# A change to a kernel

A Trainium2 kernel in raw Bass. Each change is traced through the code before it is run; then its result is given, and at the end why.

## The inputs

From the reference program:

~~~python
kernel_name = 'mk_seq_postln_d1_jaxref_r8_15bff9'
_drawn_inputs = setup_inputs
def setup_inputs(seed: int=0):
    np.random.seed(seed)
    _w = jnp.asarray
    def _L0_attn_setup():
        import jax, jax.numpy as jnp
        import numpy as np
        B, S, E, H = (2, 256, 128, 16)
        D = E // H
        key = jax.random.key(seed)
        k1, k2, k3 = jax.random.split(key, 3)
        x = jax.random.normal(k1, (B, S, E), dtype=jnp.float32)
        lim_qkv = np.sqrt(6.0 / (E + 3 * E)).astype(np.float32)
        lim_out = np.sqrt(6.0 / (E + E)).astype(np.float32)
        w_qkv = jax.random.uniform(k2, (E, 3 * E), jnp.float32, -lim_qkv, lim_qkv)
        w_out = jax.random.uniform(k3, (E, E), jnp.float32, -lim_out, lim_out)
        return {'x': x, 'w_qkv': w_qkv, 'w_out': w_out}
    _L0_attn_in = _L0_attn_setup()
    def _L0_ffn_setup():
        import jax, jax.numpy as jnp
        import numpy as np
        B, S = (4, 256)
        D_MODEL, D_FF, N_EXPERTS, TOP_K = (128, 512, 8, 2)
        T = B * S
        CAPACITY_FACTOR, MIN_CAP = (1.25, 4)
        CAP = max(int(CAPACITY_FACTOR * (T * TOP_K / N_EXPERTS)), MIN_CAP)
        key = jax.random.key(seed)
        ks = jax.random.split(key, 6)
        def w(k, shape, fan):
            return jax.random.normal(k, shape, jnp.float32) * fan ** (-0.5)
        return {'x': jax.random.normal(ks[0], (B, S, D_MODEL), jnp.float32), 'Wr': w(ks[1], (D_MODEL, N_EXPERTS), D_MODEL), 'W1': w(ks[2], (N_EXPERTS, D_MODEL, D_FF), D_MODEL), 'b1': jnp.zeros((N_EXPERTS, D_FF), jnp.float32), 'W2': w(ks[3], (N_EXPERTS, D_FF, D_MODEL), D_FF), 'b2': jnp.zeros((N_EXPERTS, D_MODEL), jnp.float32), 'fw1': w(ks[4], (D_MODEL, D_FF), D_MODEL), 'fb1': jnp.zeros((D_FF,), jnp.float32), 'fw2': w(ks[5], (D_FF, D_MODEL), D_FF), 'fb2': jnp.zeros((D_MODEL,), jnp.float32)}
    _L0_ffn_in = _L0_ffn_setup()
    _d = {'L0_attn_x': _L0_attn_in['x'], 'L0_attn_w_qkv': _L0_attn_in['w_qkv'], 'L0_attn_w_out': _L0_attn_in['w_out'], 'L0_ffn_Wr': _L0_ffn_in['Wr'], 'L0_ffn_W1': _L0_ffn_in['W1'], 'L0_ffn_b1': _L0_ffn_in['b1'], 'L0_ffn_W2': _L0_ffn_in['W2'], 'L0_ffn_b2': _L0_ffn_in['b2'], 'L0_ffn_fw1': _L0_ffn_in['fw1'], 'L0_ffn_fb1': _L0_ffn_in['fb1'], 'L0_ffn_fw2': _L0_ffn_in['fw2'], 'L0_ffn_fb2': _L0_ffn_in['fb2']}
    _x0 = _d['L0_attn_x']
    _d['L0_attn_x'] = jax.random.normal(jax.random.fold_in(jax.random.key(seed), 1), (16, 512, 128), dtype=_x0.dtype)
    del _x0
    return _d
def setup_inputs(seed=0):
    import zlib
    import numpy as np
    out = dict(_drawn_inputs(seed))
    spreads = {'L0_ffn_b1': (0.0, 0.46),
     'L0_ffn_b2': (0.0, 0.316),
     'L0_ffn_fb1': (0.0, 0.1),
     'L0_ffn_fb2': (0.0, 0.1)}
    factors = {}
    for name, (base, spread) in spreads.items():
        noise = np.random.default_rng([zlib.crc32(name.encode()), seed]).standard_normal(out[name].shape)
        drawn = base * np.exp(spread * noise) if base else spread * noise
        out[name] = jnp.asarray(drawn.astype(out[name].dtype))
    for name, factor in factors.items():
        out[name] = (out[name] * factor).astype(out[name].dtype)
    return out
~~~

## The kernel

This version passes the check below. Parts that the changes do not touch are left out, as marked.

~~~python
from contextlib import ExitStack
import concourse.bass as bass
from concourse import mybir
F32 = mybir.dt.float32
BF16 = mybir.dt.bfloat16
U32 = mybir.dt.uint32
ALU = mybir.AluOpType
ACT = mybir.ActivationFunctionType
AX = mybir.AxisListType
P = 128
BATCH, S, E = 16, 512, 128
H = 16
D = E // H
ST = S // P
SCALE = 1.0 / float(D) ** 0.5
# ... lines 16 to 22 left out
GROUP = 4
NG = H // GROUP
VW = 32
# ... lines 26 to 32 left out
UNITS = NG * ST
EPS = 1e-5
def attention(nc, ctx, block, x_dram, wqkv_dram, wout_dram, xT_dram, ident, ident_dram, z, moments, rstd, attn_last, w_r, early_loads, choice_rows, zero):
# ... lines 36 to 39 left out
    def sem(name):
        return ctx.enter_context(nc.semaphore(name))
# ... lines 42 to 65 left out
    minus_half = sb("attn_minus_half", [P, ST], F32)
# ... lines 67 to 122 left out
    def rows_of(parity):
        return slice(RG * parity, RG * parity + RG)
# ... lines 125 to 132 left out
    exp_place = {i: p for p, (kind, i) in enumerate(RING) if kind == "exp"}
    task_place = {i: p for p, (kind, i) in enumerate(RING) if kind == "misc"}
# ... lines 135 to 167 left out
    end = tasks_before(BATCH - 1, UNITS)
    @block.sync
    def _(sp):
        sp.dma_start(w_qkv[:, :], wqkv_dram).then_inc(load_qkv, 16)
        sp.dma_start(ident[:, :], ident_dram).then_inc(load_ident, 16)
        sp.dma_start(w_out[:, :], wout_dram).then_inc(load_out, 16)
        def parts_to_dram(b, c):
            for qk in range(2):
                sp.wait_ge(parts_done, 2 * b + qk + 1)
                by_copy = rows_dram[c, qk].rearrange("n m d h s -> m (d h) n s" if qk == 0 else "m n d h s -> m (d h) n s")
                for copy in range(PARTS):
                    sp.dma_start(by_copy[copy], part[qk][:, :, :]).then_inc(parts_out, 16)
        def stack_load(b, c, half):
            sp.wait_ge(parts_out, 32 * PARTS * (b + 1))
            for qk, (main, tail) in enumerate(((q_main[c], q_tail[c]), (k_main[c], k_tail[c]))):
                src = rows_dram[c, qk].rearrange("n m d h s -> (n m d) h s")
                for parity in range(2):
                    hs = slice(half * HALF + parity * HP, half * HALF + (parity + 1) * HP)
                    ps_ = slice(half * HP, (half + 1) * HP)
                    sp.dma_start(main[rows_of(parity), ps_, :], src[0:RG, hs, :]).then_inc(stack_in[c][half], 16)
                    sp.dma_start(tail[RG * parity:RG * parity + TAIL, ps_, :], src[RG:QK_ROWS, hs, :]
                                 ).then_inc(stack_in[c][half], 16)
        def rows(b, c, half):
            sp.wait_ge(mpart3, 2 * b + half + 1)
            for parity in range(2):
                for n in range(PARTS):
                    row = RG * parity + TAIL + n
                    sp.dma_start(q_tail[c][row:row + 1, half * HP:(half + 1) * HP, :],
                                 max_part[half][HP * ST * parity:HP * ST * (parity + 1), n, :]).then_inc(mrow_in[half], 16)
        for b in (0, 1):
            parts_to_dram(b, b)
            sp.wait_ge(tails_set, 2 * b + 2)
# ... lines 200 to 202 left out
        sp.wait_ge(w_r_zero, 1)
        for dst, src in early_loads:
            sp.dma_start(dst, src).then_inc(early_in, 16)
        def body(b, c):
            sp.dma_start(z[:, b * ST:(b + 1) * ST, 0:E], x_tok[b]).then_inc(load_z[c], 16)
            rows(b, c, 1)
            if b == 0:
                sp.wait_ge(zero_set, 1)
            each = 2 * TILES // BATCH
            sp.dma_start(choice_rows[:, b * each:(b + 1) * each, :], zero[:, :].unsqueeze(1).to_broadcast([P, each, E])
# ... lines 213 to 217 left out
            if b < BATCH - 2:
                sp.wait_ge(scores_b, TILES_B * b + TILES_B // 2)
                stack_load(b + 2, c, 0)
                sp.wait_ge(scores_b, TILES_B * b + TILES_B)
                stack_load(b + 2, c, 1)
        batches(body)
        sp.wait_ge(choice_zeroed, 16 * BATCH)
        sp.wait_ge(early_in, 16 * len(early_loads))
        sp.wait_ge(load_z[1], 8 * BATCH)
    @block.gpsimd
    def _(pool):
# ... lines 229 to 231 left out
        nc.gpsimd.memset(minus_half[:, :], -0.5).then_inc(minus_half_set, 1)
# ... lines 233 to 256 left out
        def root(b):
            ts = slice(b * ST, (b + 1) * ST)
            if b == 0:
                pool.wait_ge(minus_half_set, 1)
            pool.wait_ge(moments_kept, b + 1)
            nc.gpsimd.tensor_tensor(rstd[:, ts], moments[:, ts, 1], minus_half[:, :], ALU.pow).then_inc(rstd_done, 1)
        def sum_z(b, c):
# ... lines 264 to 267 left out
            zb = z[:, b * ST:(b + 1) * ST, 0:E]
            nc.gpsimd.tensor_tensor(z_stage[:, :, :], zb, attn_out[:, :, :], ALU.add).then_inc(z_staged, 1)
            pool.wait_ge(z_staged, b + 1)
            nc.gpsimd.tensor_tensor(zb, zb, attn_out[:, :, :], ALU.add).then_inc(z_kept, 1)
# ... lines 272 to 279 left out
        def body(b, c):
# ... lines 281 to 288 left out
            if b > 0:
                root(b - 1)
        batches(body)
    @block.tensor
    def _(pe):
        def claim(b, place):
# ... lines 295 to 297 left out
            elif kind == "misc":
                pe.wait_ge(misc_rd, tasks_before(of, i) + 1)
            elif (len(RING) * b + place) % RING_BANKS == SPARE_BANK:
# ... lines 301 to 310 left out
        def t_max(b, half, bank):
            pe.wait_ge(max_done, 64 * b + 32 * half + 32)
            nc.tensor.transpose(bank[0:HALF * ST, 0:P], neg_max[half][:, :, :, :].rearrange("p a q t -> p (a q t)"),
                                ident[:, :]).then_inc(misc_wr, 1)
        def t_norm(b, half, bank):
            pe.wait_ge(raw_done, 2 * b + half + 1)
            for t in range(ST):
                last = nc.tensor.transpose(bank[:, t * P:(t + 1) * P], out_raw[half][:, t * P:(t + 1) * P],
# ... lines 319 to 330 left out
        def stacks_ready(b, c, half):
            pe.wait_ge(stack_in[c][half], 64 * (b - c) + 128)
# ... lines 333 to 352 left out
        def pv(b, v_slot, u):
# ... lines 354 to 357 left out
            for j in range(GROUP):
                mm = nc.tensor.matmul(pv_ps[VW * j:VW * (j + 1), :], v_ones[v_slot][:, t, g * GROUP + j, :],
                                      probs[u % 2][:, j, :], start=(u % HALF == 0), stop=(u % HALF == HALF - 1))
            mm.then_inc(pv_done, 1)
        pe.wait_ge(load_qkv, 16)
        for b in (0, 1):
            n = 3 * b
            for i, product in enumerate(("q", "k", "v")[:3 if b == 0 else 2]):
# ... lines 366 to 390 left out
        def side_task(b, c, u, task):
# ... lines 392 to 395 left out
            elif task == "k":
                t_qk(b + 2, c, bank, 1)
            elif task == "v":
                t_v(1 - c, bank)
            elif task == "max0":
                t_max(b + 1, 0, bank)
            elif task == "max1":
                t_max(b, 1, bank)
            elif task == "norm1":
                t_norm(b - 1, 1, bank)
            elif task == "outT":
                t_outT(1 - c, bank)
            elif task == "proj":
# ... lines 409 to 413 left out
        def body(b, c):
            for u in range(UNITS):
# ... lines 416 to 428 left out
                elif b > 0:
# ... lines 430 to 432 left out
        pe.wait_ge(misc_rd, end)
        t_norm(BATCH - 1, 1, spare_bank)
        pe.wait_ge(misc_rd, end + 1)
        t_outT(1, spare_bank)
        pe.wait_ge(misc_rd, end + 2)
        t_proj(spare_bank)
    @block.scalar
    def _(act):
        def exps(b, u, heads):
            if 0 in heads and 16 * b + u >= 2:
                act.wait_ge(pv_done, 16 * b + u - 1)
            for j in heads:
                n = GROUP * u + j
                act.wait_ge(scores_b, TILES_B * b + n + 1)
                nc.scalar.activation(probs[u % 2][:, j, :], exp_bank(b, n), ACT.Exp,
                                     scale=SCALE).then_inc(exp_done, 1)
# ... lines 449 to 465 left out
        def e_max(b, half, count, bank):
            act.wait_ge(misc_wr, count + 1)
            if b >= 1:
                act.wait_ge(mrow_in[half], 96 * b)
            nc.scalar.copy(max_part[half][:, 0, :], bank[0:HALF * ST, 0:P]).then_inc(mpart1, 1)
# ... lines 471 to 478 left out
        def e_raw(b, half, count):
            act.wait_ge(pv_done, UNITS * b + HALF * half + HALF)
            act.wait_ge(misc_wr, count)
            nc.scalar.copy(out_raw[half][:, :], pv_ps[:, :]).then_inc(raw_done, 1)
# ... lines 483 to 495 left out
        def side_copy(b, c, u, task):
# ... lines 497 to 499 left out
            elif task == "k":
                e_whole(b + 2, 1, count, bank)
            elif task == "v":
                e_v(1 - c, count, bank)
            elif task == "max0":
                e_max(b + 1, 0, count, bank)
            elif task == "max1":
                e_max(b, 1, count, bank)
            elif task == "outT":
                e_outT(count, bank)
            elif task == "proj":
                e_z(b - 1, count, bank)
        def body(b, c):
            for u in range(UNITS):
# ... lines 514 to 523 left out
                elif u == 0 and b > 0:
                    e_raw(b - 1, 1, tasks_before(b, 0))
        batches(body)
        e_raw(BATCH - 1, 1, end)
        e_outT(end + 1, spare_bank)
        act.wait_ge(misc_wr, end + 3)
        nc.scalar.copy(attn_last[:, :, :], spare_bank.rearrange("p (t e) -> p t e", t=ST))
    @block.vector
    def _(dve):
# ... lines 533 to 539 left out
        def max_rest1(b, half, bank):
            n = 2 * b + half
            dve.wait_ge(mpart1, n + 1)
            nc.vector.tensor_tensor(max_rest[half][:, 0, :], bank[0:HALF * ST, 0:P], max_part[half][:, 0, :], ALU.subtract
                                    ).then_inc(misc_rd, 1)
        def max_part2(b, half, count):
            dve.wait_ge(misc_rd, count + 1)
            nc.vector.tensor_copy(max_part[half][:, 1, :], max_rest[half][:, 0, :]).then_inc(mpart2, 1)
        def max_part3(b, half):
            dve.wait_ge(mpart2, 2 * b + half + 1)
            nc.vector.tensor_tensor(max_part[half][:, 2, :], max_rest[half][:, 0, :], max_part[half][:, 1, :], ALU.subtract
# ... lines 551 to 557 left out
        def normalise(b, c, half, bank):
            dve.wait_ge(inv_done, 2 * b + half + 1)
            heads = out_tok[c][:, :, half * HALF:(half + 1) * HALF, :].rearrange("p t (s j) d -> p t j s d", s=2)
            for sub in range(2):
                last = nc.vector.tensor_tensor(heads[:, :, :, sub, :], by_head(bank)[:, :, :, sub, 0:D],
                                               inv_den[:, :, :, sub].unsqueeze(3).to_broadcast([P, ST, GROUP, D]), ALU.mult)
            last.then_inc(misc_rd, 1)
        def stats(b, t):
            if t == 0:
                dve.wait_ge(z_staged, b + 1)
            last = nc.vector.bn_stats(tile_stats[:, t, :], z_stage[:, t, :])
# ... lines 569 to 574 left out
        def first_norm(b):
            dve.wait_ge(rstd_done, b + 1)
            dve.wait_ge(z_kept, b + 1)
            for t in range(b * ST, (b + 1) * ST):
                nc.vector.tensor_scalar(z[:, t, 0:E], z[:, t, 0:E], moments[:, t, 0:1], rstd[:, t:t + 1], ALU.subtract, ALU.mult)
        def keep_moments(b):
            dve.wait_ge(aggr_done, b + 1)
            nc.vector.tensor_tensor(moments[:, b * ST:(b + 1) * ST, :], tile_moments[:, :, :], eps_col[:, :, :],
                                    ALU.add).then_inc(moments_kept, 1)
# ... lines 584 to 587 left out
        nc.vector.memset(eps_col[:, :, 1:2], EPS)
# ... lines 589 to 595 left out
        def body(b, c):
            for u in range(UNITS):
# ... lines 598 to 605 left out
                for t in range(ST):
                    if ahead is not None:
                        maximum(ahead[0], ahead[2], u % 2 * 2 + t // 2, t % 2)
                    if task.startswith("norm"):
                        if t == 1:
                            invert(count, task_bank(b, u))
                        elif t == 2 and task == "norm1":
                            normalise(b - 1, 1 - c, 1, task_bank(b, u))
                        elif t == 2:
                            normalise(b, c, 0, task_bank(b, u))
                    if before.startswith("max") and t < 2:
                        mb, half = (b + 1, 0) if before == "max0" else (b, 1)
                        if t == 0:
                            max_part2(mb, half, tasks_before(b, u - 1))
                        else:
                            max_part3(mb, half)
# ... lines 622 to 633 left out
                elif task == "max1":
                    max_rest1(b, 1, task_bank(b, u))
        batches(body)
        invert(end, spare_bank)
        normalise(BATCH - 1, 1, 1, spare_bank)
        first_norm(BATCH - 2)
TILES = BATCH * S // P
CHUNKS = BATCH
WAYS = 4
GROUPS = CHUNKS // WAYS
# ... lines 644 to 651 left out
        rows = min(P - slot % P, (e + 1) * CAP - slot)
        pieces.append((slot // P, slot % P, rows, slot - e * CAP))
        slot += rows
    return pieces
def last_expert(tile):
    return (tile * P + P - 1) // CAP
ONE_HOT = 16
NHOT = 2 * TILES // ONE_HOT
NV = 2
ROW = E + EXP
EARLY = 8
LATE = CHUNKS - EARLY
PIECES = 2 * FC
# ... lines 665 to 674 stand in the diff
NORM_TILES = ST // 2
def feed_forward(nc, ctx, block, w, ident, z, moments, rstd, attn_last, w_r, fw1, fb1, sum_rows, out_dram):
    def sb(name, shape, dt=F32):
        return ctx.enter_context(nc.sbuf_tensor(name, shape, dt))
    def ps(name, shape):
        return ctx.enter_context(nc.psum_tensor(name, shape, F32))
    def sem(name):
        return ctx.enter_context(nc.semaphore(name))
    x1_rows = nc.dram_tensor("x1_rows", [TOK, ROW], F32, kind="Internal").ap()
    fw2 = sb("fw2_sb", [P, FC, E])
    fb2 = sb("fb2_sb", [P, E])
    w1 = sb("w1_sb", [P, EXP, FF])
    w2 = sb("w2_sb", [P, EXP, FC, E])
# ... lines 688 to 700 left out
    x1T = sb("x1T", [P, CHUNKS, S])
# ... lines 702 to 709 left out
    m1, e2, sum8, den, free, keep, over_e, zeros, over, free_new = (sb(f"r1_{i}", [P, TILES]) for i in range(10))
    elig = [sb(f"elig{i}", [P, TILES], BF16) for i in range(2)]
    before = [sb(f"before{i}", [P, TILES], BF16) for i in range(2)]
# ... lines 713 to 729 left out
    stats2 = sb("stats2", [P, TILES, 6])
    shift2 = sb("shift2", [P, TILES])
    second = sb("second", [P, SLOT_TILES])
    dest = sb("dest", [P, SLOT_TILES])
    minus_half = sb("minus_half", [P, 2 * ST])
    result = y_fb
    tr_ps = ps("tr_ps", [P, S])
    logit_ps = ps("logit_ps", [P, S])
    h_ps = ps("h_ps", [P, FC, S])
    y_ps = ps("y_ps", [P, S])
    rank_ps = ps("rank_ps", [P, S])
    hot_ps = rank_ps[:, TILES:TILES + NV * SLOT_TILES]
# ... lines 742 to 747 stand in the diff
    ld_const = sem("ld_const")
    ld_exp = sem("ld_exp")
    consts = sem("consts")
    v = sem("v")
    last_eps = sem("last_eps")
    last_rstd = sem("last_rstd")
    x1_ready = sem("x1_ready")
    w_ready = sem("w_ready")
    x1_out = sem("x1_out")
    tr_wr = sem("tr_wr")
    tr_rd = sem("tr_rd")
    lt_wr = sem("lt_wr")
# ... lines 760 to 765 left out
    y_rd = sem("y_rd")
    elig_done = sem("elig_done")
    rank_wr = sem("rank_wr")
    hi_done = sem("hi_done")
    hot_done = sem("hot_done")
    hot_used = sem("hot_used")
    rows_done = sem("rows_done")
    gather_in = [sem(f"gather_in{t}") for t in range(SLOT_TILES)]
    zc_done = sem("zc_done")
    logit_e = sem("logit_e")
    over_done = sem("over_done")
    sums_added = sem("sums_added")
    weighed = sem("weighed")
# ... lines 779 to 784 stand in the diff
    out_ready = sem("out_ready")
    out_ready2 = sem("out_ready2")
    out_out = sem("out_out")
    def place(k):
        return k if k < EARLY else k + EXP
    x1_view = x1_rows.rearrange("(p n) x -> p n x", n=TILES)
    choice_view = sum_rows[0:2 * TOK, :].rearrange("(p c n) e -> c p n e", c=2, n=TILES)
    out_view = out_dram.rearrange("b (t p) e -> b p t e", p=P)
    N_FB, N_CONST, N_EXP = 2 * 16, 6 * 16, 4 * 16
    def tiles_of(k):
        return slice(k * ST, (k + 1) * ST)
    def loaded(k, c):
        return x1T[:, 2 * (k % RING_LOADS) + c, :].rearrange("p (t e) -> p t e", t=ST)
    @block.sync
    def _(sp):
        for dst, src in ((order[:, :], w["order"]), (upto_f[:, :], w["upto"]), (token_f[:, :, :, :], w["token_no"]),
                         (lo_f[:, :], w["slot_lo"]), (hi_f[:, :], w["slot_hi"]), (spare[:, :], w["spare"])):
            sp.dma_start(dst, src).then_inc(ld_const, 16)
        for dst, src in ((fw2[:, :, :], w["fw2"].rearrange("(c p) n -> p c n", p=P)),
                         (fb2[:, :], w["fb2"].rearrange("(a n) -> a n", a=1).to_broadcast([P, E]))):
            sp.dma_start(dst, src).then_inc(ld_fb, 16)
        for dst, src in ((w1[:, :, :], w["W1"].rearrange("e p n -> p e n")), (b1[:, :, :], w["b1"]),
                         (w2[:, :, :, :].rearrange("p e c n -> p (e c) n"),
                          w["W2"].rearrange("e (c p) n -> p (e c) n", p=P)),
                         (b2[:, :, :].rearrange("p e n -> p (e n)"),
                          w["b2"].rearrange("(a e) n -> a (e n)", a=1).to_broadcast([P, EXP * E]))):
            sp.dma_start(dst, src).then_inc(ld_exp, 16)
        sp.wait_ge(w_ready, 1)
        for k in range(CHUNKS):
            sp.dma_start(x1_view[:, tiles_of(k), :], z[:, tiles_of(k), :]).then_inc(x1_out, 16)
        sp.wait_ge(scatter_out, 16 * SLOT_TILES)
        for k in range(CHUNKS + STORE_LAG):
            if k < CHUNKS:
                if k >= RING_LOADS:
                    sp.wait_ge(sums_added, k - RING_LOADS + 1)
                for c in range(2):
# ... lines 821 to 830 stand in the diff
        pool.wait_ge(consts, 1)
        pool.wait_ge(last_eps, 1)
        last = tiles_of(CHUNKS - 1)
        nc.gpsimd.tensor_tensor(rstd[:, last], moments[:, last, 1], minus_half[:, 0:ST], ALU.pow).then_inc(last_rstd, 1)
        def gather(t):
            pool.indirect_dma_start(out=gathered[:, t, :], out_offset=None, in_=x1_rows,
                                    in_offset=bass.IndirectOffsetOnAxis(ap=from_row[:, t:t + 1], axis=0)
                                    ).then_inc(gather_in[t], 16)
        def scatter(t):
            pool.wait_ge(weighed, last_expert(t) + 1)
            pool.indirect_dma_start(out=sum_rows, out_offset=bass.IndirectOffsetOnAxis(ap=to_row[:, t:t + 1], axis=0),
                                    in_=gathered[:, t, 0:E], in_offset=None).then_inc(scatter_out, 16)
        pool.wait_ge(rows_done, 1)
        pool.wait_ge(x1_out, 16 * CHUNKS)
        for t in range(AHEAD):
            gather(t)
        for t in range(SLOT_TILES):
# ... lines 848 to 870 stand in the diff
            pe.wait_ge(x1_ready, k + 1)
            if k > 1:
                pe.wait_ge(tr_rd, k - 1)
            for t in range(ST):
                mm = nc.tensor.transpose(tr_x[k % 2][:, t * P:(t + 1) * P], z[:, k * ST + t, 0:E], ident[:, :])
            mm.then_inc(tr_wr, 1)
        def router(g):
            pe.wait_ge(tr_rd, g * WAYS + WAYS)
            for j in range(WAYS):
                mm = nc.tensor.matmul(logit_ps[VW * j:VW * (j + 1), :], w_r[:, :], x1T[:, g * WAYS + j, :],
                                      start=True, stop=True)
            mm.then_inc(lt_wr, 1)
        def back(g):
# ... lines 884 to 886 left out
            for t in range(ST):
                mm = nc.tensor.transpose(rank_ps[:, t * P:(t + 1) * P], logitT[:, t * P:(t + 1) * P], ident[:, :])
            mm.then_inc(lg_wr, 1)
# ... lines 890 to 893 left out
        def hots(n):
            pe.wait_ge(hot_done, n + 1)
            for j in range(ONE_HOT):
                mm = nc.tensor.matmul(hot_ps, one_lo[n % 2][:, j, :], one_hi[n % 2][:, j, :, :].rearrange("p v t -> p (v t)"),
                                      start=(n == 0 and j == 0), stop=(n == NHOT - 1 and j == ONE_HOT - 1))
            mm.then_inc(hot_used, 1)
        def layer1(k, f):
            if k > 0:
                pe.wait_ge(h_rd, FC * (place(k) - 1) + f + 1)
            nc.tensor.matmul(h_ps[:, f, :], fw1[:, f * P:(f + 1) * P], x1T[:, k, :], start=True, stop=True).then_inc(h_wr, 1)
        def layer2(k, t):
            bank = y_ps if k < EARLY else y_e[(k - EARLY) % 2]
            if t == 0:
                pe.wait_ge(h_rd, FC * place(k) + FC)
                if k < EARLY:
                    if k > 0:
                        pe.wait_ge(y_rd, k)
                elif k < EARLY + 2:
# ... lines 912 to 921 stand in the diff
            g = (k - WAYS) // WAYS
            if g >= 0 and k % WAYS == 0:
                router(g)
            if g >= 0 and k % WAYS == 2:
                back(g)
        layer1(0, 0)
        router(GROUPS - 1)
        layer1(0, 1)
        back(GROUPS - 1)
        for f in (2, 3):
            layer1(0, f)
        pe.wait_ge(ld_fb, N_FB)
        for k in range(EARLY):
            for piece in range(PIECES):
                if piece >= FC:
                    layer2(k, piece - FC)
                elif k + 1 < EARLY:
# ... lines 939 to 946 left out
        def rows_T(e):
            for tile, _, _, _ in pieces_of(e):
                pe.wait_ge(gather_in[tile], 16)
            if e >= 2:
                pe.wait_ge(tr_rd, CHUNKS + e - 1)
            for tile, first, n, at in pieces_of(e):
                rows = slice(first, first + n)
                mm = nc.tensor.transpose(tr_e[e % 2][:, at:at + n], gathered[rows, tile, 0:E], ident[rows, rows])
            mm.then_inc(tr_wr, 1)
        def expert2(e):
            pe.wait_ge(h_rd, FC * (EARLY + e) + FC)
            if e >= 2:
                pe.wait_ge(weighed, e - 1)
            elif e == 0:
                pe.wait_ge(y_rd, EARLY)
            for t, (_, first, n, at) in enumerate(pieces_of(e)):
                for f in range(FC):
                    mm = nc.tensor.matmul(y_e[e % 2][first:first + n, t * P:(t + 1) * P],
                                          hidden[(EARLY + e) % 2][:, f, at:at + n], w2[:, e, f, :],
                                          start=(f == 0), stop=(f == FC - 1))
            mm.then_inc(y_wr, 1)
        pe.wait_ge(ld_exp, N_EXP)
        rows_T(0)
        for e in range(EXP):
            if e + 1 < EXP:
                rows_T(e + 1)
            pe.wait_ge(tr_rd, CHUNKS + e + 1)
            for f in range(FC):
                pe.wait_ge(h_rd, FC * (EARLY + e - 1) + f + 1)
# ... lines 976 to 980 left out
        for f in range(FC):
            layer1(EARLY, f)
        expert2(EXP - 1)
        for k in range(EARLY, CHUNKS):
            if k + 1 < CHUNKS:
# ... lines 986 to 990 left out
    def _(act):
# ... lines 992 to 997 left out
        def keep_logits(g):
            act.wait_ge(lg_wr, g + 1)
            nc.scalar.copy(logits[:, g * WAYS * ST:(g + 1) * WAYS * ST, :].rearrange("p (j t) e -> p t j e", t=ST),
                           rank_ps[:, :].rearrange("p (t j x) -> p t j x", t=ST, x=VW)[:, :, :, 0:EXP]).then_inc(lg_kept, 1)
        def gelus(at, width, bias, tiles=range(FC)):
            for f in tiles:
# ... lines 1004 to 1006 left out
                nc.scalar.activation(hidden[at % 2][:, f, 0:width], h_ps[:, f, 0:width], ACT.Gelu,
                                     bias=bias[:, f:f + 1]).then_inc(h_rd, 1)
        def keep_y(k):
            act.wait_ge(y_wr, place(k) + 1)
            if k < EARLY:
                nc.scalar.copy(y_fb[:, tiles_of(k), :], y_ps[:, :].rearrange("p (t e) -> p t e", t=ST)).then_inc(y_rd, 1)
                return
            act.wait_ge(over_done, 1)
            for t in range(ST):
                tile = k * ST + t
                ins = nc.scalar.activation(y_fb[:, tile, :], y_e[(k - EARLY) % 2][:, t * P:(t + 1) * P], ACT.Identity,
                                           scale=over[:, tile:tile + 1])
            ins.then_inc(y_rd, 1)
        for k in range(CHUNKS):
# ... lines 1021 to 1029 left out
        for k in range(1, EARLY):
# ... lines 1031 to 1033 left out
                nc.scalar.activation(cand[:, :, :], zc[:, :, :], ACT.Exp).then_inc(logit_e, 1)
                nc.scalar.activation(e2[:, :], e2[:, :], ACT.Exp).then_inc(logit_e, 1)
            keep_y(k - 1)
        keep_y(EARLY - 1)
        def keep_T(e):
            act.wait_ge(tr_wr, CHUNKS + e + 1)
            if e >= 2:
                act.wait_ge(h_wr, FC * (EARLY + e - 2) + FC)
            nc.scalar.copy(gatheredT[:, e % 2, :, :].rearrange("p t e -> p (t e)")[:, 0:CAP],
                           tr_e[e % 2][:, 0:CAP]).then_inc(tr_rd, 1)
        act.wait_ge(ld_exp, N_EXP)
        keep_T(0)
        for e in range(EXP):
# ... lines 1047 to 1052 stand in the diff
            for tile in range(k * ST, k * ST + NORM_TILES):
                last = nc.scalar.activation(result[:, tile, :], z[:, tile, 0:E], ACT.Identity,
                                            scale=rstd[:, tile:tile + 1], bias=shift2[:, tile:tile + 1])
            last.then_inc(out_ready, 1)
        gelus(place(EARLY), S, fb1)
        for k in range(EARLY + 1, CHUNKS):
            gelus(place(k), S, fb1)
            keep_y(k - 1)
# ... lines 1061 to 1069 stand in the diff
        def step(ins):
            done[0] += 1
            ins.then_inc(v, 1)
            dve.wait_ge(v, done[0])
        def each(col, tiles=TILES):
            return col.unsqueeze(2).to_broadcast([P, tiles, EXP])
        vec = nc.vector
        dve.sem_inc(x1_ready, CHUNKS - 1)
        last = tiles_of(CHUNKS - 1)
        step(vec.tensor_tensor(z[:, last, 0:E], z[:, last, 0:E], attn_last[:, :, :], ALU.add))
        for t in range(ST):
            ins = vec.bn_stats(stats1[:, t, :], z[:, last.start + t, 0:E])
        step(ins)
        for t in range(ST):
            ins = vec.bn_aggr(moments[:, last.start + t, :], stats1[:, t, :])
        step(ins)
        vec.tensor_scalar(moments[:, last, 1], moments[:, last, 1], EPS, None, ALU.add).then_inc(last_eps, 1)
        dve.wait_ge(ld_const, N_CONST)
        vec.tensor_scalar(upto_less[:, :], upto_f[:, :], -1.0, None, ALU.add)
# ... lines 1089 to 1095 left out
        for tile in range(last.start, last.stop):
            ins = vec.tensor_scalar(z[:, tile, 0:E], z[:, tile, 0:E], moments[:, tile, 0:1], rstd[:, tile:tile + 1],
                                    ALU.subtract, ALU.mult)
        ins.then_inc(x1_ready, 1)
        n_g = TILES // GROUPS
        wide = order[:, :].unsqueeze(1).to_broadcast([P, n_g, EXP])
        for g in range(GROUPS):
            ts = slice(g * n_g, (g + 1) * n_g)
            dve.wait_ge(lg_kept, g + 1)
            step(vec.tensor_reduce(m1[:, ts], logits[:, ts, :], AX.X, ALU.max))
            step(vec.tensor_tensor(zc[:, ts, :], logits[:, ts, :], each(m1[:, ts], n_g), ALU.subtract))
            step(vec.tensor_scalar(zc[:, ts, :], zc[:, ts, :], -104.0, None, ALU.max))
            step(vec.scalar_tensor_tensor(cand[:, ts, :], zc[:, ts, :], 0.0, wide, ALU.is_equal, ALU.mult))
            step(vec.tensor_reduce(m1[:, ts], cand[:, ts, :], AX.X, ALU.max))
            step(vec.tensor_tensor(oh1[:, ts, :], cand[:, ts, :], each(m1[:, ts], n_g), ALU.is_equal))
            step(vec.scalar_tensor_tensor(slot_of[:, ts, :], oh1[:, ts, :], -1000.0, zc[:, ts, :], ALU.mult, ALU.add))
            step(vec.tensor_reduce(e2[:, ts], slot_of[:, ts, :], AX.X, ALU.max))
            step(vec.tensor_tensor(cand[:, ts, :], slot_of[:, ts, :], each(e2[:, ts], n_g), ALU.is_equal))
            step(vec.tensor_tensor(cand[:, ts, :], cand[:, ts, :], wide, ALU.mult))
            step(vec.tensor_reduce(m1[:, ts], cand[:, ts, :], AX.X, ALU.max))
            step(vec.tensor_tensor(oh2[:, ts, :], cand[:, ts, :], each(m1[:, ts], n_g), ALU.is_equal))
            step(vec.tensor_tensor(assign[:, ts, :], oh1[:, ts, :], oh2[:, ts, :], ALU.add))
        dve.sem_inc(zc_done, 1)
        def slots_of(e):
            step(vec.tensor_tensor(keep[:, :], elig[e % 2][:, :], over_e[:, :], ALU.subtract))
            vec.scalar_tensor_tensor(slot_of[:, :, e], rank_bank(e), float(e * CAP), keep[:, :], ALU.add, ALU.mult)
        for e in range(EXP):
            step(vec.tensor_tensor(elig[e % 2][:, :], assign[:, :, e], free[:, :], ALU.mult))
            vec.tensor_tensor_scan(before[e % 2][:, :], elig[e % 2][:, :], zeros[:, :], 0.0, ALU.add, ALU.add
# ... lines 1125 to 1127 left out
            if e == 3:
                dve.wait_ge(logit_e, 2)
                step(vec.tensor_reduce(sum8[:, :], cand[:, :, :], AX.X, ALU.add))
                step(vec.reciprocal(score[:, 0, :], sum8[:, :]))
            elif e == 4:
                step(vec.tensor_tensor(score[:, 1, :], score[:, 0, :], e2[:, :], ALU.mult))
                step(vec.tensor_tensor(den[:, :], score[:, 0, :], score[:, 1, :], ALU.add))
                step(vec.tensor_scalar(den[:, :], den[:, :], 1e-9, None, ALU.max))
            elif e == 5:
                step(vec.reciprocal(den[:, :], den[:, :]))
                step(vec.tensor_tensor(score[:, :, :], score[:, :, :], den[:, :].unsqueeze(1).to_broadcast([P, 2, TILES]),
                                       ALU.mult))
            elif e == 6:
                vec.tensor_tensor(dense[:, :, :], oh1[:, :, :], each(score[:, 0, :]), ALU.mult)
            elif e == 7:
                step(vec.tensor_tensor(zc[:, :, :], oh2[:, :, :], each(score[:, 1, :]), ALU.mult))
            dve.wait_ge(rank_wr, e + 1)
            step(vec.scalar_tensor_tensor(over_e[:, :], rank_bank(e), float(CAP), elig[e % 2][:, :], ALU.is_gt, ALU.mult))
            step(vec.tensor_tensor(free[:, :], free[:, :], over_e[:, :], ALU.subtract))
        slots_of(EXP - 1)
        vec.tensor_scalar(over[:, :], free[:, :], -1.0, 1.0, ALU.mult, ALU.add).then_inc(over_done, 1)
        dve.wait_ge(over_done, 1)
        vec.tensor_reduce(slot_c[:, 0, :], slot_of[:, :, :], AX.X, ALU.max)
        step(vec.tensor_reduce(slot_c[:, 1, :], slot_of[:, :, :], AX.X, ALU.add))
        step(vec.tensor_tensor(slot_c[:, 1, :], slot_c[:, 1, :], slot_c[:, 0, :], ALU.subtract))
        step(vec.tensor_scalar(slot_c[:, :, :], slot_c[:, :, :], float(P - 1), None, ALU.add))
# ... lines 1154 to 1158 left out
        for n in range(NHOT):
            c, t0 = n // (NHOT // 2), n % (NHOT // 2) * ONE_HOT
            ts = slice(t0, t0 + ONE_HOT)
            if n >= 2:
                dve.wait_ge(hot_used, n - 1)
            hi = hi_c[:, c, ts].unsqueeze(2).to_broadcast([P, ONE_HOT, SLOT_TILES])
            lo = lo_c[:, c, ts].unsqueeze(2).to_broadcast([P, ONE_HOT, P])
# ... lines 1166 to 1169 left out
            vec.tensor_tensor(one_hi[n % 2][:, :, :, :], is_hi[n % 2][:, :, :].unsqueeze(2).to_broadcast([P, ONE_HOT, NV, SLOT_TILES]),
                              token_b[:, c, ts, :].unsqueeze(3).to_broadcast([P, ONE_HOT, NV, SLOT_TILES]), ALU.mult
                              ).then_inc(hot_done, 1)
            if n == 0:
                step(vec.tensor_tensor(dense[:, :, :], dense[:, :, :], zc[:, :, :], ALU.add))
                vec.tensor_tensor(z[:, :, E:ROW], dense[:, :, :], each(free[:, :]), ALU.mult).then_inc(w_ready, 1)
        dve.wait_ge(hot_used, NHOT)
        step(vec.tensor_copy(found[:, :, :], hot_ps.rearrange("p (v t) -> p v t", v=NV)))
        vec.scalar_tensor_tensor(miss[:, :], found[:, 0, :], 0.0, spare[:, :], ALU.is_equal, ALU.mult)
        vec.scalar_tensor_tensor(dest[:, :], found[:, 1, :], float(2 * TILES), found[:, 0, :], ALU.mult, ALU.add)
        vec.scalar_tensor_tensor(row_f[:, :], found[:, 1, :], float(TILES), found[:, 0, :], ALU.mult, ALU.add)
        step(vec.tensor_scalar(second[:, :], found[:, 0, :], float(TILES), float(-TILES), ALU.is_gt, ALU.mult))
        vec.scalar_tensor_tensor(to_f[:, :], dest[:, :], -1.0, miss[:, :], ALU.add, ALU.add)
        step(vec.scalar_tensor_tensor(from_f[:, :], row_f[:, :], -1.0, second[:, :], ALU.add, ALU.add))
# ... lines 1184 to 1186 left out
        def add_over(k, addend):
            for tile in range(k * ST, (k + 1) * ST):
                ins = vec.scalar_tensor_tensor(z[:, tile, 0:E], addend(tile), over[:, tile:tile + 1], z[:, tile, 0:E],
                                               ALU.mult, ALU.add)
            return ins
        def early_y(k):
            dve.wait_ge(y_rd, k + 1)
            yb = y_fb[:, tiles_of(k), :]
            step(vec.tensor_tensor(yb, yb, fb2[:, :].unsqueeze(1).to_broadcast([P, ST, E]), ALU.add))
# ... lines 1196 to 1199 left out
        for e in range(EXP):
            dve.wait_ge(y_wr, EARLY + e + 1)
            y = y_e[e % 2][:, :].rearrange("p (t e) -> p t e", e=E)
            for t, (tile, first, n, _) in enumerate(pieces_of(e)):
                rows = slice(first, first + n)
                ins = vec.tensor_tensor(gathered[rows, tile, 0:E], y[rows, t, :], b2[rows, e, :], ALU.add)
            step(ins)
            for tile, first, n, _ in pieces_of(e):
                rows = slice(first, first + n)
                ins = vec.tensor_scalar(gathered[rows, tile, 0:E], gathered[rows, tile, 0:E],
                                        gathered[rows, tile, E + e:E + e + 1], None, ALU.mult)
            ins.then_inc(weighed, 1)
            if e == 0:
                dve.wait_ge(ld_fb, N_FB)
                dve.wait_ge(x1_out, 16 * CHUNKS)
            early_y(e)
# ... lines 1216 to 1250 stand in the diff
    with (nc.sbuf_tensor("z", [P, TILES, ROW], F32) as z, nc.sbuf_tensor("moments", [P, TILES, 2], F32) as moments,
          nc.sbuf_tensor("rstd", [P, TILES], F32) as rstd, nc.sbuf_tensor("attn_last", [P, ST, E], F32) as attn_last,
          nc.sbuf_tensor("ident", [P, P], F32) as ident, nc.sbuf_tensor("zero_row", [P, E], F32) as zero,
          nc.sbuf_tensor("w_r", [P, VW], F32) as w_r,
          nc.sbuf_tensor("fw1_sb", [P, FF], F32) as fw1, nc.sbuf_tensor("fb1_sb", [P, FC], F32) as fb1):
        with ExitStack() as ctx:
            block = ctx.enter_context(nc.Block())
            nc.disable_value_cache = True
            attention(nc, ctx, block, x, w_qkv, w_out, w["xT"], ident, w["ident"], z, moments, rstd, attn_last, w_r,
                      ((w_r[:, 0:EXP], w["Wr"]), (fw1[:, :], w["fw1"]), (fb1[:, :], w["fb1"])), choice_rows, zero)
            nc.disable_value_cache = False
        with ExitStack() as ctx:
            block = ctx.enter_context(nc.Block())
            feed_forward(nc, ctx, block, w, ident, z, moments, rstd, attn_last, w_r, fw1, fb1, sum_rows, out)
# ... lines 1265 to 1298 left out
~~~

## The check

Each version is built for the chip and then run in the instruction-level simulator with its race detector on. The run must end, and the outputs must be finite and agree with the reference within bounds. A version can fail by a data race, a semaphore race, a deadlock, NaN or inf, wrong values, a read of memory that it has not written, or a refusal by the build. The simulator fills memory that was never written with NaN and refuses most reads of bytes that still belong to an earlier tile. The race detector takes semaphore waits and drains, with what follows from them, as order. Queue order serves between TensorE's matmuls and transposes, except in the row-tile case below; on another engine it does not order a compute instruction's write after an earlier compute instruction's read, whatever the distance. It also counts as data races, when nothing orders them, two engines on one PSUM bank and 32-partition quadrant, reads included; two matmuls from different row tiles of one tiling mode into one bank and quadrant; and two Pool instructions in which different Q7 cores both read or both write the same 16 partitions, the cores being counted from each operand's start partition. A wait on an engine's compute instruction covers its earlier compute instructions. Most reads of SBUF or PSUM bytes last written under another tensor's name are refused, padding included.

## Change 1, to the kernel above

~~~diff
--- before.py
+++ after.py
@@ -665,10 +665,12 @@
 RANK_AT = [2, 4, 6, 8, 10, 12, 14, 16]
 HOT_AT = [26, 29, 32, 35, 38, 41, 44, 47]
 AHEAD = 15
-SINGLE = 2
+SINGLE = 1
 BESIDE = 12
-PAIRED = (CHUNKS - SINGLE) // 2
-ROOTS = [(2 * j, 2 * j + 2) for j in range(PAIRED)] + [(k, k + 1) for k in range(2 * PAIRED, CHUNKS)]
+PAIRED = (CHUNKS - 1 - SINGLE) // 2
+ROOTS = [(2 * j, 2 * j + 2) for j in range(PAIRED)] + [(k, k + 1) for k in range(2 * PAIRED, CHUNKS - 1)]
+LAST_TILES = (CHUNKS - 1) * ST
+HALVES = [slice(LAST_TILES, LAST_TILES + ST // 2), slice(LAST_TILES + ST // 2, LAST_TILES + ST)]
 RING_LOADS = 4
 STORE_LAG = 10
 SUM_ROWS = 2 * TOK + SLOT_TILES * P
@@ -742,6 +744,7 @@
     tr_x = [tr_ps, y_ps]
     tr_e = [tr_ps, logit_ps]
     y_e = [y_ps, rank_ps]
+    last_banks = [tr_ps, rank_ps]
     def rank_bank(e):
         return (rank_ps, tr_ps)[e % 2][:, 0:TILES]
     ld_fb = sem("ld_fb")
@@ -779,6 +782,9 @@
     scatter_out = sem("scatter_out")
     sum_load = [sem(f"sum_load{i}") for i in range(RING_LOADS)]
     stats2_done = sem("stats2_done")
+    second_added = sem("second_added")
+    last_y = sem("last_y")
+    last_ready = sem("last_ready")
     aggr2_done = sem("aggr2_done")
     rstd2_done = sem("rstd2_done")
     shift2_done = sem("shift2_done")
@@ -821,10 +827,17 @@
                     sp.dma_start(loaded(k, c), choice_view[c, :, tiles_of(k), :]).then_inc(sum_load[k % RING_LOADS], 16)
             if k >= STORE_LAG:
                 n = k - STORE_LAG
-                sp.wait_ge(out_ready, n + 1)
-                sp.wait_ge(out_ready2, n + 1)
-                sp.dma_start(out_view[n], result[:, tiles_of(n), :]).then_inc(out_out, 16)
-        sp.wait_ge(out_out, 16 * CHUNKS)
+                if n < CHUNKS - 1:
+                    sp.wait_ge(out_ready, n + 1)
+                    sp.wait_ge(out_ready2, n + 1)
+                    sp.dma_start(out_view[n], result[:, tiles_of(n), :]).then_inc(out_out, 16)
+                else:
+                    for half, ts in enumerate(HALVES):
+                        sp.wait_ge(out_ready, n + 1 + half)
+                        sp.wait_ge(last_ready, 1 + half)
+                        sp.dma_start(out_view[n][:, half * (ST // 2):(half + 1) * (ST // 2), :], result[:, ts, :]
+                                     ).then_inc(out_out, 16)
+        sp.wait_ge(out_out, 16 * (CHUNKS + 1))
     @block.gpsimd
     def _(pool):
         nc.gpsimd.memset(minus_half[:, :], -0.5).then_inc(consts, 1)
@@ -848,23 +861,31 @@
             scatter(t)
             if t + AHEAD < SLOT_TILES:
                 gather(t + AHEAD)
-        def root(j):
-            first, end = ROOTS[j]
-            ts = slice(first * ST, end * ST)
+        def add_second(j):
+            k = ROOTS[j][0]
+            pool.wait_ge(sum_load[k % RING_LOADS], 32 * (k // RING_LOADS + 1))
+            nc.gpsimd.tensor_tensor(loaded(k, 0), loaded(k, 0), loaded(k, 1), ALU.add).then_inc(second_added, 1)
+        def root(j, ts):
             pool.wait_ge(aggr2_done, j + 1)
-            nc.gpsimd.tensor_tensor(rstd[:, ts], moments[:, ts, 1], minus_half[:, 0:(end - first) * ST], ALU.pow).then_inc(rstd2_done, 1)
+            nc.gpsimd.tensor_tensor(rstd[:, ts], moments[:, ts, 1], minus_half[:, 0:ts.stop - ts.start], ALU.pow
+                                    ).then_inc(rstd2_done, 1)
         def normalise(k, j):
             pool.wait_ge(shift2_done, j + 1)
             for tile in range(k * ST + NORM_TILES, (k + 1) * ST):
                 last = nc.gpsimd.tensor_scalar(result[:, tile, :], z[:, tile, 0:E], rstd[:, tile:tile + 1],
                                                shift2[:, tile:tile + 1], ALU.mult, ALU.add)
             last.then_inc(out_ready2, 1)
-        for j in range(len(ROOTS)):
-            root(j)
+        add_second(0)
+        for j, (first, end) in enumerate(ROOTS):
+            if j + 1 < PAIRED:
+                add_second(j + 1)
+            root(j, slice(first * ST, end * ST))
             if j > 0:
                 for k in range(*ROOTS[j - 1]):
                     normalise(k, j - 1)
-        normalise(CHUNKS - 1, len(ROOTS) - 1)
+        normalise(CHUNKS - 2, len(ROOTS) - 1)
+        for half, ts in enumerate(HALVES):
+            root(len(ROOTS) + half, ts)
     @block.tensor
     def _(pe):
         def chunk_T(k):
@@ -912,10 +933,14 @@
                     pe.wait_ge(weighed, EXP - 1 + k - EARLY)
                 else:
                     pe.wait_ge(y_rd, k - 1)
+            if k == CHUNKS - 1:
+                bank = last_banks[2 * t // ST]
             for f in range(FC):
                 mm = nc.tensor.matmul(bank[:, t * P:(t + 1) * P], hidden[place(k) % 2][:, f, t * P:(t + 1) * P], fw2[:, f, :],
                                       start=(f == 0), stop=(f == FC - 1))
-            if t == ST - 1:
+            if k == CHUNKS - 1 and t % 2 == 1:
+                mm.then_inc(last_y, 1)
+            elif k < CHUNKS - 1 and t == ST - 1:
                 mm.then_inc(y_wr, 1)
         for k in range(CHUNKS):
             chunk_T(k)
@@ -1047,6 +1072,11 @@
             if e + 1 < EXP:
                 keep_T(e + 1)
             gelus(EARLY + e, CAP, b1[:, e, :])
+        def normalise_last(half):
+            act.wait_ge(shift2_done, len(ROOTS) + half + 1)
+            tile = HALVES[half].start
+            nc.scalar.activation(result[:, tile, :], z[:, tile, 0:E], ACT.Identity,
+                                 scale=rstd[:, tile:tile + 1], bias=shift2[:, tile:tile + 1]).then_inc(out_ready, 1)
         root_of = [j for j, (first, end) in enumerate(ROOTS) for _ in range(first, end)]
         def normalise(k):
             act.wait_ge(shift2_done, root_of[k] + 1)
@@ -1061,9 +1091,10 @@
             if k >= BESIDE:
                 for j in range(*ROOTS[k - BESIDE]):
                     normalise(j)
-        keep_y(CHUNKS - 1)
-        for j in range(ROOTS[CHUNKS - BESIDE][0], CHUNKS):
+        for j in range(ROOTS[CHUNKS - BESIDE][0], CHUNKS - 1):
             normalise(j)
+        for half in range(2):
+            normalise_last(half)
     @block.vector
     def _(dve):
         done = [0]
@@ -1216,35 +1247,54 @@
             ins = late_bias(EARLY + e)
         step(ins)
         def add_choices(k):
-            dve.wait_ge(sum_load[k % RING_LOADS], 32 * (k // RING_LOADS + 1))
             zb = z[:, tiles_of(k), 0:E]
-            step(vec.tensor_tensor(zb, zb, loaded(k, 0), ALU.add))
-            vec.tensor_tensor(zb, zb, loaded(k, 1), ALU.add).then_inc(sums_added, 1)
+            if k % 2 == 0 and k < 2 * PAIRED:
+                dve.wait_ge(second_added, k // 2 + 1)
+            else:
+                dve.wait_ge(sum_load[k % RING_LOADS], 32 * (k // RING_LOADS + 1))
+                step(vec.tensor_tensor(zb, zb, loaded(k, 1), ALU.add))
+            vec.tensor_tensor(zb, zb, loaded(k, 0), ALU.add).then_inc(sums_added, 1)
             dve.wait_ge(sums_added, k + 1)
-            if k >= EARLY:
+            if EARLY <= k < CHUNKS - 1:
                 dve.wait_ge(y_rd, k + 1)
                 step(vec.tensor_tensor(zb, zb, y_fb[:, tiles_of(k), :], ALU.add))
-        def statistics(first, end):
-            for k in range(first, end):
-                add_choices(k)
-                for tile in range(k * ST, (k + 1) * ST):
-                    ins = vec.bn_stats(stats2[:, tile, :], z[:, tile, 0:E])
+        def last_half_y(half):
+            dve.wait_ge(last_y, half + 1)
+            for tile in range(HALVES[half].start, HALVES[half].stop):
+                t = tile - LAST_TILES
+                ins = vec.scalar_tensor_tensor(z[:, tile, 0:E], last_banks[half][:, t * P:(t + 1) * P],
+                                               over[:, tile:tile + 1], z[:, tile, 0:E], ALU.mult, ALU.add)
             step(ins)
-            for tile in range(first * ST, end * ST):
+        def statistics(ts):
+            for tile in range(ts.start, ts.stop):
+                ins = vec.bn_stats(stats2[:, tile, :], z[:, tile, 0:E])
+            step(ins)
+            for tile in range(ts.start, ts.stop):
                 ins = vec.bn_aggr(moments[:, tile, :], stats2[:, tile, :])
             step(ins)
-            ts = slice(first * ST, end * ST)
             vec.tensor_scalar(moments[:, ts, 1], moments[:, ts, 1], EPS, None, ALU.add).then_inc(aggr2_done, 1)
-        def scale_and_shift(j):
-            ts = slice(ROOTS[j][0] * ST, ROOTS[j][1] * ST)
+        def scale_and_shift(j, ts):
             dve.wait_ge(rstd2_done, j + 1)
             vec.scalar_tensor_tensor(shift2[:, ts], moments[:, ts, 0], -1.0, rstd[:, ts], ALU.mult, ALU.mult
                                      ).then_inc(shift2_done, 1)
+        tiles_in = [slice(first * ST, end * ST) for first, end in ROOTS]
         for j, (first, end) in enumerate(ROOTS):
-            statistics(first, end)
+            for k in range(first, end):
+                add_choices(k)
+            statistics(tiles_in[j])
             if j > 0:
-                scale_and_shift(j - 1)
-        scale_and_shift(len(ROOTS) - 1)
+                scale_and_shift(j - 1, tiles_in[j - 1])
+        add_choices(CHUNKS - 1)
+        scale_and_shift(len(ROOTS) - 1, tiles_in[-1])
+        for half in range(2):
+            last_half_y(half)
+            statistics(HALVES[half])
+        for half in range(2):
+            scale_and_shift(len(ROOTS) + half, HALVES[half])
+            dve.wait_ge(shift2_done, len(ROOTS) + half + 1)
+            tile = HALVES[half].stop - 1
+            vec.tensor_scalar(result[:, tile, :], z[:, tile, 0:E], rstd[:, tile:tile + 1], shift2[:, tile:tile + 1],
+                              ALU.mult, ALU.add).then_inc(last_ready, 1)
 def program(nc, x, w_qkv, w_out, w, out):
     sum_rows = nc.dram_tensor("sum_rows", [SUM_ROWS, E], F32, kind="Internal").ap()
     choice_rows = sum_rows[0:2 * TOK, :].rearrange("(p r) e -> p r e", p=P)
~~~

### Trace

1. The hunks, in order.
- Constants: `SINGLE` 1, `PAIRED`, `ROOTS`, new `LAST_TILES`, `HALVES`.
- `last_banks = [tr_ps, rank_ps]`, and semaphores `second_added`, `last_y`, `last_ready`.
- SP: the last chunk is stored in two halves; the final count is `16 * (CHUNKS + 1)`.
- Pool: `add_second` on `x1T`, `root(j, ts)`, two half roots at the end.
- PE: chunk 15 goes to `last_banks` and increments `last_y` instead of `y_wr`.
- ACT: `keep_y(15)` removed, `normalise` ends at 14, `normalise_last` added.
- DVE: `add_choices` split by parity, `last_half_y`, `statistics(ts)`, `scale_and_shift(j, ts)`, one tile per half normalised.

2. Constants. `PAIRED` = (16-1-1)//2 = 7. `ROOTS` = (0,2) ... (12,14), (14,15), eight entries covering chunks 0..14. `LAST_TILES` = 60, `HALVES` = 60:62 and 62:64. `root_of` has 15 entries, and its largest index is now 14. ACT at k = 12..15 uses ROOTS[0..3], then starts from ROOTS[4][0] = 8. Chunks 0..14 are each normalised once, in order.

3. Store counts. `out_ready` receives 15 increments from `normalise` and 2 from `normalise_last`; SP waits 1..15, then 16 and 17. `out_ready2` receives 15 and is awaited to 15. `last_ready` receives 2, awaited at 1 and 2. `out_out` receives 15 + 2 = 17 DMAs, equal to CHUNKS + 1. ACT writes tiles 60 and 62 (`.start`), DVE 61 and 63 (`.stop - 1`), so each two-tile store is fully written. `out_view[15][:, 0:2, :]` matches `result[:, 60:62, :]`.

4. Does `add_second` race with the loads? `pool.wait_ge(sum_load[k % RING_LOADS], 32 * (k // RING_LOADS + 1))` gives, for k=0, 32 on slot 0; for k=6, 64 on slot 2; for k=12, 128 on slot 0. Both DMAs have landed at those values. DVE then waits `second_added` at k//2+1, adds `loaded(k, 0)` and increments `sums_added`. SP reloads the slot for k+4 only after `sums_added` reaches k+1. Pool's read of `loaded(k, 1)` and its write are therefore before the reload.

5. Semaphore use of `sum_load`. Chunk 14 fails `k < 2 * PAIRED`, so DVE waits 128 on slot 2. Load 14 was issued after `sums_added` ≥ 11, which follows `second_added` for chunk 10, which follows Pool's wait at 96. The next increments are thus ordered after the previous wait, although a different engine waits. Odd chunks keep their DVE wait.

6. Are the Pool operands legal? `loaded` views are fp32 SBUF, all starting at partition 0, so each Q7 core keeps its own 16 partitions. The bytes of `x1T` were last read by PE in early `layer1`; SP's wait for `scatter_out` stands between, through `weighed` and `y_wr`. `minus_half` has 8 columns and is sliced to 8, 4 or 2. No operand lies in PSUM.

7. Could Pool and DVE wait on each other? Pool issues `add_second(0)`, then `add_second(1)` before `root(0)`. DVE at j=1 needs `second_added` 2, already placed before the root that waits `aggr2_done` 1. Middle, DVE j=5 (chunk 10) needs `second_added` 6. Pool issues it at its j=4 after normalising chunks 4 and 5 at its j=3; that wants `shift2_done` 3, supplied by DVE at j=3. At j=6 and 7 Pool adds nothing further; DVE needs only 7 in total, and gets 7.

8. Could the SP lag hold the loads? Load 11 follows store 0, which needs ACT's `normalise(0)` at k=12. That needs `shift2_done` 1, reached with loads 0..3. ACT at k=15 needs `shift2_done` 4, reached with loads up to 9, none behind a store, and `y_rd` 10. Load 15 follows store 4, which needs `out_ready` 5 (ACT k=14) and `out_ready2` 5 (Pool j=3). DVE's `add_choices(CHUNKS - 1)` precedes `scale_and_shift(7)`, so chunks 12..14 wait on load 15, but load 15 needs none of them. No cycle.

9. PE banks. At k=15, `2 * t // ST` is 0,0,1,1: `tr_ps` columns 0:256, `rank_ps` columns 256:512. Is `rank_ps` free? Chunk 13 used it; `pe.wait_ge(y_rd, k - 1)` at t=0 is 14, and `keep_y(13)` is the fourteenth increment. The wait at t=0 also precedes the t=2 switch.

10. Is `tr_ps` free, since no new wait was added for it? Its last writer was `rows_T(6)`, its last reader `keep_T(6)`. PE waits `tr_rd` ≥ CHUNKS + 7 in the expert loop at e=6, before any late chunk. DVE's old `rank_bank(7)` reads lie before the gathers that fed `rows_T`. The bank is idle.

11. DVE reads of those banks. `last_half_y(0)` waits `last_y` 1, incremented on the last matmul of t=1, while PE writes only `rank_ps`. `last_half_y(1)` waits 2, after t=3. The Trainium skill's PSUM page makes collisions a matter of bank and quadrant; `tr_ps` and `rank_ps` are different banks, and `keep_y(14)` reads `y_ps`. Each t group finishes before the next starts in the same bank, so the cleared bits do no harm. Indices `t*P` match PE's columns.

12. Counts lost from `y_wr` and `y_rd`. `y_wr` now ends at 23; `keep_y(14)` waits place(14)+1 = 23. `y_rd` ends at 15; DVE waits at most 15. The waits inside `gelus` are left out; the printed waits need no twenty-fourth.

13. Values and DVE ordering. Chunk 15 formerly got `over * y` through `keep_y`; now `scalar_tensor_tensor` multiplies by `over` and adds `z` after the wait on `sums_added` 16. `late_bias` still covers it. One tensor input is PSUM, one SBUF, with an SBUF scalar: legal. `statistics` puts a `step` after `bn_stats` and `bn_aggr`; before it, `last_half_y` ends in `step`, and `add_choices` ends in a wait for every chunk.

14. The tail. `aggr2_done` reaches 9 and 10, Pool `root(8)` and `root(9)` wait exactly those, and `rstd2_done` 9 and 10 let DVE compute `shift2`. Does DVE read its own `shift2` as a scalar too early? `dve.wait_ge(shift2_done, len(ROOTS) + half + 1)` closes it, as the Trainium skill's VectorE page demands a semaphore there. `rstd` comes from Pool under `rstd2_done`. Tiles 60..63 of `result` have no earlier writer or reader now.

15. Weighing. Every new count matches its waits, ring slots are released only after both readers, and only rounding order changes for even chunks. The riskiest new access is chunk 15's matmul into `tr_ps`; the `tr_rd` wait in the expert loop closes it. The unseen `gelus` waits leave a small remainder. The forecast is a pass.

Verdict before the run: it passes the check (chance of passing: 88 in 100).

### Result

The version passed the check.

## Why change 1 passed

A near version failed with a data race:

~~~text
PsumBankConflict: PSUM bank conflict (core 0): DVE READ(rank_ps) and the earlier PE WRITE(rank_ps) both use PSUM bank 7, partitions 0-31, and nothing orders them: the earlier instruction is PE instruction #5192 and engine DVE is only synchronized with PE instructions through #5180.
Prior Instruction I-15101 :  PE Matmult out=[dt.float32@rank_ps_set+384:[[512, 128], [1, 128]]] in=[dt.float32@fw2_sb_set+384:[[512, 128], [1, 128]], dt.float32@hidden1_set+1920:[[2048, 128], [1, 128]]] start_tensor_calc=False stop_tensor_calc=True tile_size=(128, 128) tile_position=(0, 0)  update:S[last_y]++1
[cut]
~~~

From that version to this one (the hunks that bear on the fault; 8 others are left out):

~~~diff
--- before.py
+++ after.py
@@ -743,4 +745,5 @@
     tr_e = [tr_ps, logit_ps]
     y_e = [y_ps, rank_ps]
+    last_banks = [tr_ps, rank_ps]
     def rank_bank(e):
         return (rank_ps, tr_ps)[e % 2][:, 0:TILES]
@@ -915,10 +934,12 @@
                 else:
                     pe.wait_ge(y_rd, k - 1)
+            if k == CHUNKS - 1:
+                bank = last_banks[2 * t // ST]
             for f in range(FC):
                 mm = nc.tensor.matmul(bank[:, t * P:(t + 1) * P], hidden[place(k) % 2][:, f, t * P:(t + 1) * P], fw2[:, f, :],
                                       start=(f == 0), stop=(f == FC - 1))
-            if k == CHUNKS - 1:
+            if k == CHUNKS - 1 and t % 2 == 1:
                 mm.then_inc(last_y, 1)
-            elif t == ST - 1:
+            elif k < CHUNKS - 1 and t == ST - 1:
                 mm.then_inc(y_wr, 1)
         for k in range(CHUNKS):
@@ -1227,31 +1259,41 @@
                 dve.wait_ge(y_rd, k + 1)
                 step(vec.tensor_tensor(zb, zb, y_fb[:, tiles_of(k), :], ALU.add))
-        def last_chunk_y(t):
-            tile = (CHUNKS - 1) * ST + t
-            dve.wait_ge(last_y, t + 1)
-            step(vec.scalar_tensor_tensor(z[:, tile, 0:E], y_e[(CHUNKS - 1 - EARLY) % 2][:, t * P:(t + 1) * P],
-                                          over[:, tile:tile + 1], z[:, tile, 0:E], ALU.mult, ALU.add))
-        def statistics(first, end):
+        def last_half_y(half):
+            dve.wait_ge(last_y, half + 1)
+            for tile in range(HALVES[half].start, HALVES[half].stop):
+                t = tile - LAST_TILES
+                ins = vec.scalar_tensor_tensor(z[:, tile, 0:E], last_banks[half][:, t * P:(t + 1) * P],
+                                               over[:, tile:tile + 1], z[:, tile, 0:E], ALU.mult, ALU.add)
+            step(ins)
+        def statistics(ts):
+            for tile in range(ts.start, ts.stop):
+                ins = vec.bn_stats(stats2[:, tile, :], z[:, tile, 0:E])
+            step(ins)
+            for tile in range(ts.start, ts.stop):
+                ins = vec.bn_aggr(moments[:, tile, :], stats2[:, tile, :])
+            step(ins)
+            vec.tensor_scalar(moments[:, ts, 1], moments[:, ts, 1], EPS, None, ALU.add).then_inc(aggr2_done, 1)
+        def scale_and_shift(j, ts):
+            dve.wait_ge(rstd2_done, j + 1)
+            vec.scalar_tensor_tensor(shift2[:, ts], moments[:, ts, 0], -1.0, rstd[:, ts], ALU.mult, ALU.mult
+                                     ).then_inc(shift2_done, 1)
+        tiles_in = [slice(first * ST, end * ST) for first, end in ROOTS]
+        for j, (first, end) in enumerate(ROOTS):
             for k in range(first, end):
                 add_choices(k)
-                for t in range(ST):
-                    if k == CHUNKS - 1:
-                        last_chunk_y(t)
-                    ins = vec.bn_stats(stats2[:, k * ST + t, :], z[:, k * ST + t, 0:E])
-            step(ins)
-            for tile in range(first * ST, end * ST):
-                ins = vec.bn_aggr(moments[:, tile, :], stats2[:, tile, :])
-            step(ins)
-            ts = slice(first * ST, end * ST)
-            step(vec.tensor_scalar(rstd[:, ts], moments[:, ts, 1], EPS, -0.5, ALU.add, ALU.mult))
-            vec.scalar_tensor_tensor(shift2[:, ts], moments[:, ts, 0], -1.0, rstd[:, ts], ALU.mult, ALU.mult
-                                     ).then_inc(shift2_done, 1)
-        for first, end in ROOTS:
-            statistics(first, end)
-        dve.wait_ge(shift2_done, len(ROOTS))
-        for tile in range((CHUNKS - 1) * ST + NORM_TILES, CHUNKS * ST):
-            ins = vec.tensor_scalar(result[:, tile, :], z[:, tile, 0:E], rstd[:, tile:tile + 1], shift2[:, tile:tile + 1],
-                                    ALU.mult, ALU.add)
-        ins.then_inc(last_ready, 1)
+            statistics(tiles_in[j])
+            if j > 0:
+                scale_and_shift(j - 1, tiles_in[j - 1])
+        add_choices(CHUNKS - 1)
+        scale_and_shift(len(ROOTS) - 1, tiles_in[-1])
+        for half in range(2):
+            last_half_y(half)
+            statistics(HALVES[half])
+        for half in range(2):
+            scale_and_shift(len(ROOTS) + half, HALVES[half])
+            dve.wait_ge(shift2_done, len(ROOTS) + half + 1)
+            tile = HALVES[half].stop - 1
+            vec.tensor_scalar(result[:, tile, :], z[:, tile, 0:E], rstd[:, tile:tile + 1], shift2[:, tile:tile + 1],
+                              ALU.mult, ALU.add).then_inc(last_ready, 1)
 def program(nc, x, w_qkv, w_out, w, out):
     sum_rows = nc.dram_tensor("sum_rows", [SUM_ROWS, E], F32, kind="Internal").ap()
~~~

It holds because, for the last chunk, the VectorE reads and the TensorE writes never share a PSUM bank unless a wait separates them. The easiest place to break this was starting on chunk 15 before all four column groups were finished.

In the near version every group incremented `last_y` and all four lay in `y_e[(CHUNKS - 1 - EARLY) % 2]`, which is `rank_ps`. The message fits the `last_chunk_y(0)` read. Four matmuls per group put t=0 through #5180 and t=3 through #5192, which writes from column 384. After `dve.wait_ge(last_y, t + 1)` at 1, VectorE knew only #5180, while TensorE could still write the other groups. Disjoint columns do not help: the Trainium skill's PSUM page and the checker both count bank and 32-partition quadrant.

Here `bank = last_banks[2 * t // ST]` sends t=0,1 to `tr_ps` and t=2,3 to `rank_ps`, and `if k == CHUNKS - 1 and t % 2 == 1` signals once per finished bank. `dve.wait_ge(last_y, half + 1)` therefore covers every write to the bank read. `tr_ps` is free through `pe.wait_ge(tr_rd, CHUNKS + e + 1)`, and `rank_ps` through `pe.wait_ge(y_rd, k - 1)`.

On a chip. No chip run of this version is shown, and a pass in the simulator leaves that open.

The trace in hindsight. The forecast was right. Step 11 decided it, with steps 9 and 10 showing both banks free.

Step 8 is false in "chunks 12..14 wait on load 15". `scale_and_shift(6)`, for chunks 12 and 13, is issued in the j=7 loop trip, before `add_choices(CHUNKS - 1)`. Only chunk 14, under `scale_and_shift(7)`, waits on load 15. The conclusion that no cycle exists stands.

Step 15 names only the even chunks for a changed rounding order. The odd chunks and chunk 14 change too, since `add_choices` now adds `loaded(k, 1)` before `loaded(k, 0)`, where the old code added them the other way round.

Step 13's "`late_bias` still covers it" rested on lines left out, and step 12 left the `gelus` waits open. The pass settles both for the simulator, as well as the handover of `sum_load` waits between Pool and VectorE in step 5.

To carry over. When a consumer on another engine is started before a whole PSUM tile is finished, check that each signal covers the last write to the entire bank and quadrant being read, and that any bank newly brought in is already drained by its former readers.
